# A change to a kernel

A Trainium2 kernel in raw Bass. Each change is traced through the code before it is run; then its result is given, and at the end why.

## The inputs

The reference program's inputs, by name, type and shape:

~~~text
L0_attn_x: float32 [1, 2048, 128]
L0_attn_ln1_w: float32 [128]
L0_attn_mu_r: float32 [128]
L0_attn_mu_k: float32 [128]
L0_attn_mu_v: float32 [128]
L0_attn_mu_w: float32 [128]
L0_attn_mu_g: float32 [128]
L0_attn_Wr: float32 [128, 128]
L0_attn_Wk: float32 [128, 128]
L0_attn_Wv: float32 [128, 128]
L0_attn_Wg: float32 [128, 128]
L0_attn_Wo: float32 [128, 128]
L0_attn_w0: float32 [128]
L0_attn_wA: float32 [128, 64]
L0_attn_wB: float32 [64, 128]
L0_attn_u: float32 [16, 8]
L0_attn_gn_w: float32 [16, 8]
L0_attn_gn_b: float32 [16, 8]
L0_attn_ln2_w: float32 [128]
L0_attn_ffn_w1: float32 [128, 512]
L0_attn_ffn_w2: float32 [512, 128]
L0_ffn_w_switch: float32 [128, 8]
L0_ffn_b_switch: float32 [8]
L0_ffn_w1: float32 [8, 128, 512]
L0_ffn_b1: float32 [8, 512]
L0_ffn_w2: float32 [8, 512, 128]
L0_ffn_b2: float32 [8, 128]
L0_c: float32 [1, 128]
L0_wmod: float32 [128, 768]
L1_attn_in_proj_w: float32 [512, 128]
L1_attn_conv_w: float32 [256, 1, 4]
L1_attn_conv_b: float32 [256]
L1_attn_x_proj_w: float32 [296, 256]
L1_attn_dt_proj_w: float32 [256, 8]
L1_attn_dt_proj_b: float32 [256]
L1_attn_A_log: float32 [256, 16]
L1_attn_D_param: float32 [256]
L1_attn_out_proj_w: float32 [128, 256]
L1_ffn_gate_w: float32 [16, 128]
L1_ffn_expert_bias: float32 [16]
L1_ffn_w_gate: float32 [16, 128, 128]
L1_ffn_w_up: float32 [16, 128, 128]
L1_ffn_w_down: float32 [16, 128, 128]
L1_ffn_shared_gate_w: float32 [128, 128]
L1_ffn_shared_up_w: float32 [128, 128]
L1_ffn_shared_down_w: float32 [128, 128]
L1_c: float32 [1, 128]
L1_wmod: float32 [128, 768]
~~~

## The kernel

This version passes the check below. Parts that the changes do not touch are left out, as marked.

~~~python
import itertools
from contextlib import ExitStack
import concourse.bass as bass
from concourse import mybir
P = 128
T = 2048
N = 512
NCH = T // N
WD_AT = 38600
ARENA_W = WD_AT + 3 * 17 * P
NT = T // P
H, DK = 16, 8
LORA = 64
# ... lines 14 to 19 left out
NS = 16
# ... lines 21 to 27 left out
LAST = NCH - 1
SIDE_STEPS = {"y_copy": ["y_copy_0", "y_copy_1"], "gated": ["gated_0", "gated_1"], "rsF": ["lnF", "rsF"], "turned": ["g_turned"]}
def chain(engine, names, first=NS):
# ... lines 31 to 85 left out
VEC = ["ln1_w", "mu_r", "mu_k", "mu_v", "mu_w", "mu_g", "w0", "u", "gn_w", "gn_b", "ln2_w",
       "c0", "c1", "b_rows", "eps5", "eps6", "two", "one", "x_low", "x_sign", "w_low", "w_sign",
# ... lines 88 to 90 left out
CST = {"head_sum": P, "gn_mean": P, "gn_centre": P, "reduce": 2 * 32, "spread": DK * P}
# ... lines 92 to 98 left out
def columns(widths):
    at, out = 0, {}
    for name, w in widths.items():
# ... lines 102 to 107 left out
    return ([(f"centre{k}", i) for i in range(NCH)] + [(f"var{k}", i) for i in range(NCH)],
            [(f"sq{k}", i) for i in range(NCH)] + each_chunk(f"ln{k}", f"rs{k}"),
            each_chunk(f"norm{k}", f"mod{k}"))
def rmsnorm(k):
    return (each_chunk(f"ms{k}"), [(f"sq{k}", i) for i in range(NCH)] + each_chunk(f"ln{k}", f"rs{k}"),
            each_chunk(f"norm{k}"))
ORDER = [0, 2, 4, 6, 1, 3, 5, 7]
NR = NCH * DK
LAG_R = 9
KV_AHEAD = 4
# ... lines 118 to 123 stand in the diff
           31: [("g_silu", 3)]}
RUK_AT, BONUS_AT, V_LO_AT, SUM_AT = {22: 3}, {27: 3}, {}, {2 * DK - 1: 0, 3 * DK - 1: 1, NR - 2: 2}
for _j in range(LAST):
    _q = _j * DK
    PROJECT_AT.update({_q + max(0, 1 - _j): [("v", _j + 1)], _q + 2: [("lora_a", _j + 1)], _q + 3: [("k", _j + 1)], _q + 4: [("lora_b", _j + 1)],
                       _q + 6: [("r", _j + 1)], _q + 7: [("head_ruk", _j)]})
    COPY_AT.update({_q + 2 - (_j > 0): [("v_copy", _j + 1), ("v_hi", _j + 1)], _q + 3: [("lora_tanh", _j + 1)], _q + 4: [("k_copy", _j + 1)],
                    _q + 5: [("w_exp", _j + 1), ("decay", _j + 1)], _q + 7: [("r_copy", _j + 1)]})
    RUK_AT[_q + 2], BONUS_AT[_q + 7], V_LO_AT[_q + 2 - (_j > 0)] = _j, _j, _j + 1
PROJECT_BANK = {("v", 0): (6, ("lnA", 2)), ("lora_a", 0): (7, ("lnA", 3)), ("k", 0): (4, ("mod_copy", 0)), ("lora_b", 0): (5, ("mod_copy1", 0)), ("r", 0): (0, ("lnB", 0)),
                ("v", 1): (3, ("lnB", 3)), ("v", 2): (3, ("r_copy", 1)), ("v", 3): (3, ("r_copy", 2)),
                ("lora_a", 1): (0, ("r_copy", 0)), ("lora_a", 2): (1, ("lnB", 1)), ("lora_a", 3): (0, ("o", 0)),
                ("g", 0): (3, ("r_copy", 3)), ("g", 1): (3, ("g_silu", 0)), ("g", 2): (3, ("g_silu", 1)), ("g", 3): (3, ("g_silu", 2)), ("head_ruk", 3): (1, ("o", 1))}
for _j in range(LAST):
    PROJECT_BANK.update({("k", _j + 1): (3, ("v_copy", _j + 1)), ("lora_b", _j + 1): (_j % 2, ("lora_tanh", _j + 1)), ("r", _j + 1): (3, ("k_copy", _j + 1)),
                         ("head_ruk", _j): (_j % 2, ("w_exp", _j + 1))})
TAIL_PE = {NR - 1: [("gn_centred", 0), ("gn_centred", 1)], NR: [("gn_centred", 2), ("gn_var", 0)]}
def kv_aside(q):
    return q < NR - 1 and q % DK in (3, 7)
def one(*steps):
    return [(s, 0) for s in steps]
def sequences():
    pe, act, dve, pool = [], [], [], []
    engines = {"pe": pe, "act": act, "dve": dve, "pool": pool}
    def add(to, *parts):
        for part in parts:
            to.extend(part)
# ... lines 151 to 162 stand in the diff
        if kv_aside(q):
            pool.append(kv_name(q))
    for q in range(NR + LAG_R - 1):
        i, k = divmod(q, DK)
        if q < NR:
            pe.append((f"spread{ORDER[k]}", i))
            pe += PROJECT_AT.get(q, [])
            if k == 2:
                act.append(("decay_bank", i))
            if kv_aside(q):
                act.append((f"spread_copy{ORDER[k]}", i))
            for step, j in COPY_AT.get(q, ()):
                act += gates(j) if step == "gn_gates" else [(step, j)]
# ... lines 176 to 181 stand in the diff
                dve.append(("bonus", BONUS_AT[q]))
            pool.append((f"prod{ORDER[k]}", i))
            if q in V_LO_AT:
                pool.append(("v_lo", V_LO_AT[q]))
            if kv_aside(q + KV_AHEAD):
                pool.append(kv_name(q + KV_AHEAD))
            if q in SUM_AT:
                dve.append(("o", SUM_AT[q]))
            if q == F_W_HI_AT:
                act.append(("f_w_hi", 0))
            if q == F_W_LO_AT:
                pool.append(("f_w_lo", 0))
# ... lines 194 to 200 left out
    add(pe, [("gn_var", 1), ("gn_centred", 3), ("gn_var", 2)], wo(0), [("gn_var", 3)], wo(1), one("msC"), wo(2), [("msC", 1)], wo(3), [("msC", 2), ("msC", 3)])
    add(act, [("gn_sq", 0), ("gn_sq", 1), ("gn_sq", 2)], gn_rs(0), gates(LAST), gn_rs(1), [("gn_sq", 3)], gn_rs(2), gn_rs(3), *(rs_c(i) for i in range(NCH)))
    add(dve, one("gn_scaled"), [("o", LAST)], gn_norm(0), [("gn_scaled", 1)], gn_norm(1), one("x1"), [("gn_scaled", 2)], gn_norm(2), [("x1", 1), ("gn_scaled", 3)], gn_norm(3), norm_c(0),
# ... lines 204 to 206 left out
    ln_pe, ln_act, ln_dve = layernorm("D")
    for i in range(NCH + 1):
        if i < NCH:
            pe += [(f"up{f}", i) for f in range(NF)] + ([("centreD", i - 2)] if i >= 2 else [])
            act += [(s, i) for s in ("gelu0", "gelu1", "f_hi0", "gelu2", "f_hi1", "gelu3", "f_hi2", "f_hi3")]
            if i >= 2:
                act.append(("sqD", i - 2))
            pool += [("f_lo0", i), ("f_lo2", i)]
            dve.append(("f_lo1", i))
        if i == NCH:
            pe.append(("varD", 0))
# ... lines 218 to 223 left out
    add(pe, one("router"), [("h_turn", t) for t in range(NT // 2)], one("prefix", "totals"), [("h_turn", t) for t in range(NT // 2, NT)], one("slot_turn"),
        [("dispatch", t) for t in range(SCALE_AT)], one("scale_turn"), [("dispatch", t) for t in range(SCALE_AT, NT)], [("e_up", 0), ("e_up", 1)])
    ln_rs = lambda i: [("lnD", i), ("rsD", i)]
    add(act, ln_rs(0), ln_rs(1), [("sqD", 2), ("sqD", 3)], ln_rs(2), ln_rs(3), [("h_turned", 0), ("h_turned", 1)], one("r_exp"),
        [("h_turned", 2), ("h_turned", 3)], one("slot_row", "scale_row", "buf0"), [("e_relu", 1)])
    add(dve, ln_dve, one(*R_STEPS[:8]), [("h_turned_lo", 0)], one(*R_STEPS[8:]))
    for t in range(NT):
        if t % 4 == 2 and t < NT - 4:
            dve.append(("h_turned_lo", t // 4 + 1))
        dve.append(("onehot", t))
        if t in SCALE_STEPS:
            dve.append((SCALE_STEPS[t], 0))
    add(dve, one("buf1"), [("e_relu", 0)])
# ... lines 237 to 252 left out
    add(act, one("a_exp"), [("sqE", 0)], ln_rs(0), [("sqE", 1), ("modE", 0)], ln_rs(1), xb_copy(0), [("sqE", 2), ("modE", 1)], ln_rs(2), xb_copy(1), [("sqE", 3), ("modE", 2)], ln_rs(3),
        [("modE", 3)], u(0), one("dt_w_hi"), xb_copy(2), raw(0), u(1), xb_copy(3), [("gate0_tanh", 0)], raw(1), u(2), [("gate1_tanh", 0), ("z0_silu", 0)], raw(2),
        [("z1_silu", 0)], u(3), one("bc_mid"), sp(0), sp(1), sp(2), sp(3))
    norm_e = lambda i: [("normE", i)]
    rest = lambda i: [("bc_r1", i), ("dt_parts", i)]
    add(dve, [("kept_x", 0), ("kept_x", 1)], sums(0), places(3), one("xb_zero"), [("kept_x", 2)], sums(1), norm_e(0), [("kept_x", 3)], sums(2), norm_e(1), sums(3), conv(0, 0), norm_e(2), conv(1, 0), norm_e(3),
        conv(0, 1), conv(1, 1), one("dt_w"), conv(0, 2), rest(0), conv(1, 2), conv(0, 3), rest(1), conv(1, 3), one("a_neg", "st_zero"), rest(2), [("dt_hi", LAST), ("dt_parts", LAST)],
# ... lines 260 to 338 left out
def build(nc, X_in, vec_in, core_in, cst_in, wA_in, wmod_in, cstB_in, wB1_in, wB2_in, wC_in, sel_in, wD_in, out):
# ... lines 340 to 354 left out
    with ctx:
# ... lines 356 to 359 left out
        vec_loaded, core_loaded, wmod_loaded, cst_loaded, wa_loaded, cstb_loaded, wb_loaded, wc_loaded, out_stored = map(
            sem, ["vec_loaded", "core_loaded", "wmod_loaded", "cst_loaded", "wa_loaded", "cstb_loaded", "wb_loaded", "wc_loaded", "out_stored"])
# ... lines 362 to 374 left out
        def upto(step, i=0):
            engine, n = count[step, i]
            return finished[engine], n
        def done(step, i=0):
            engine, n = count[step, i]
            assert order[engine].pop(0) == (step, i), (step, i)
            return finished[engine], 1
# ... lines 382 to 391 left out
        core = sb("core", [P, core_n])
# ... lines 393 to 401 left out
        ABASE = sb("abase", [P, DI * NS])
# ... lines 403 to 410 left out
        ps = ctx.enter_context(nc.psum_tensor("ps", [P, 8 * N], f32))
        def col(name):
            k = VEC.index(name)
            return vec[:, k:k + 1]
# ... lines 415 to 419 left out
        def C(name, part=slice(None)):
            a, w = cst_at[name]
            return cst[part, a:a + w]
        def W(name, part=slice(None)):
            a, w = wa_at[name]
            return wA[part, a:a + w]
# ... lines 426 to 433 left out
        S = area(0, DK * SV).rearrange("p (v t) -> p v t", v=DK)
        H1 = wC[:, 0:T + 1]
        M0 = area(2 * 2052, T)
        at = DK * SV
        HLN, M2, K, R, DEC, V, G = (area(at + j * T, T) for j in range(7))
        at += 7 * T
        PR = area(at, 8 * N).rearrange("p (s t) -> p s t", s=8)
        v_parts = over_arena("v_parts", WD_AT, 2 * T, f32r).rearrange("p (s t) -> p s t", s=2)
        KVX = over_arena("kv_aside", WD_AT + 2 * T, 2 * N, f32).rearrange("p (s t) -> p s t", s=2)
        WP = over_arena("folded", WD_AT + 2 * T + 2 * N, 4 * P + LORA, f32)
        wp_at = {name: (k * P, wa_at[w][1]) for k, (name, w) in enumerate((n, MIXED[n][0]) for n in ("v", "k", "r", "g", "lora_a"))}
        TA = over_arena("lora_tanh", WD_AT + 2 * T + 2 * N + 4 * P + LORA, N, f32)
        T1, T2, T3 = K, R, DEC
# ... lines 447 to 455 left out
        spread_r = over_arena("spread_r", at + wa_n + cst_at["spread"][0], DK * P, f32r)
# ... lines 457 to 543 left out
        def ch(buf, i, off=0):
            return buf[:, i * N + off:(i + 1) * N + off]
        def half(h, i, rows=P):
            return ps[0:rows, (4 * h + i) * N:(4 * h + i + 1) * N]
        def bank(b, lo=0, hi=P):
            return ps[lo:hi, b * N:(b + 1) * N]
# ... lines 550 to 558 left out
        def _(sp):
# ... lines 560 to 565 left out
            sp.dma_start(cst, cst_in).then_inc(cst_loaded, 16)
            sp.dma_start(wA, wA_in).then_inc(wa_loaded, 16)
# ... lines 568 to 631 left out
        def _(pe):
# ... lines 633 to 649 left out
                              mtmp[:, 4 + layer:5 + layer], start=True, stop=True)
                last.then_inc(*done(f"mod{layer}"))
            sweep("msB", CORE_("mean"), T2, 0, ["sqB", "normA"])
            def project(name, i):
                b, freed = PROJECT_BANK[name, i]
                pe.wait_ge(*upto(*freed))
                if name == "lora_b":
                    pe.wait_ge(*upto("lora_tanh", i))
                    mm(bank(b), W("wB", slice(0, LORA)), TA[0:LORA], start=True, stop=True).then_inc(*done("lora_b", i))
                elif name == "head_ruk":
# ... lines 660 to 671 stand in the diff
                if i < LAST:
                    pe.wait_ge(*(upto("bonus", LAST), column("scan{}", NR - 5), column("scan{}", NR - 2))[i])
                pe.wait_ge(*upto("o", i))
                mm(bank(CENTRE_BANK[i]), C("gn_centre"), ch(O, i), start=True, stop=True).then_inc(*done("gn_centred", i))
            def gn_var(i):
                pe.wait_ge(*upto("gn_sq", i))
                pe.wait_ge(*(upto("o", LAST) if i == LAST else column("scan{}", (NR - 4, NR - 3, NR - 1)[i])))
                mm(bank(VAR_BANK[i]), C("gn_mean"), ch(T1, i), start=True, stop=True).then_inc(*done("gn_var", i))
            def wo_b(i):
                pe.wait_ge(*upto("gn_b_gate", i))
                pe.wait_ge(*upto("gn_scaled", i))
                mm(bank(CENTRE_BANK[i]), W("Wo"), ch(V, i), start=True, stop=False).then_inc(*done("wo_b", i))
            def wo(i):
                pe.wait_ge(*upto("gn_gate", i))
                mm(bank(CENTRE_BANK[i]), W("Wo"), ch(O, i), start=False, stop=True).then_inc(*done("wo", i))
            def ms_c(i):
                pe.wait_ge(*upto("sqC", i))
                pe.wait_ge(*upto("gn_norm", i))
                mm(bank(VAR_BANK[i]), CORE_("mean"), ch(T2, i), start=True, stop=True).then_inc(*done("msC", i))
            tail = {"gn_centred": gn_centred, "gn_var": gn_var}
            pe.wait_ge(cst_loaded, 16)
            pe.wait_ge(*upto("spread_r"))
            for q in range(NR + LAG_R - 1):
                i, v = q // DK, ORDER[q % DK]
                if q < NR:
                    if q >= 4:
                        pe.wait_ge(*column("spread_copy{}" if kv_aside(q - 4) else "scan{}", q - 4))
                    else:
                        pe.wait_ge(*upto(("k_copy", "w_exp", "v_copy", "lora_tanh")[q]))
                    for part, ready in enumerate(("v_hi", "v_lo")):
                        pe.wait_ge(*upto(ready, i))
                        last = mm(bank(4 + q % 4), spread_r[:, v * P:(v + 1) * P], ch(v_parts[:, part, :], i), start=(part == 0), stop=(part == 1))
                    last.then_inc(*done(f"spread{v}", i))
# ... lines 705 to 1051 left out
        def _(act):
            A = nc.scalar.activation
            def square_of(step, src, dst, waits, i):
                for w in waits:
                    act.wait_ge(*upto(w, i))
                A(ch(dst, i), src, ACT.Square).then_inc(*done(step, i))
            def square(step, src, dst, waits):
                for i in range(NCH):
                    square_of(step, src(i), dst, waits, i)
            def rsqrt_of(k, h, buf, eps, waits, i):
                for w in waits:
                    act.wait_ge(*upto(w, i))
                A(ch(buf, i), half(h, i), ACT.Ln, bias=eps).then_inc(*done(f"ln{k}", i))
                act.wait_ge(*upto(f"ln{k}", i))
                A(ch(buf, i), ch(buf, i), ACT.Exp, scale=-0.5).then_inc(*done(f"rs{k}", i))
            def rsqrt(k, h, buf, eps, waits):
                for i in range(NCH):
                    rsqrt_of(k, h, buf, eps, waits, i)
            def evict(step, h, dst, func, waits, rows=P, scale=1.0):
                for i in range(NCH):
                    for w in waits:
                        act.wait_ge(*upto(w, i))
                    A(ch(dst, i)[0:rows], half(h, i, rows), func, scale=scale).then_inc(*done(step, i))
            nc.scalar.preload_act_table_set("natural_log_exp_and_others")
            act.wait_ge(vec_loaded, 16)
# ... lines 1077 to 1088 stand in the diff
                act.wait_ge(*upto("v_lo", i))
                A(ch(V, i), ch(G, i), ACT.Copy, scale=col("gn_b")).then_inc(*done("gn_b_gate", i))
                act.wait_ge(*upto("gn_b_gate", i))
                A(ch(G, i), ch(G, i), ACT.Copy, scale=col("gn_w")).then_inc(*done("gn_w_gate", i))
            def projected(name, i):
                return bank(PROJECT_BANK[name, i][0])
            def copy_of(step, name, dst, i, func=ACT.Copy):
# ... lines 1096 to 1103 stand in the diff
                    act.wait_ge(*upto("lora_b", i - 1))
                A(TA[0:LORA], projected("lora_a", i)[0:LORA], ACT.Tanh).then_inc(*done("lora_tanh", i))
            def w_exp(i):
                act.wait_ge(*upto("lora_b", i))
                A(ch(DEC, i), projected("lora_b", i), ACT.Exp, bias=col("w0")).then_inc(*done("w_exp", i))
            def decay(i):
                act.wait_ge(*upto("w_exp", i))
# ... lines 1111 to 1124 stand in the diff
                    if i:
                        act.wait_ge(*upto(f"scan{ORDER[-1]}", i - 1))
                    else:
                        act.wait_ge(*upto("lnB", 2))
                    act.wait_ge(*upto("decay", i))
                    A(bank(2), ch(DEC, i), ACT.Copy).then_inc(*done("decay_bank", i))
                if kv_aside(q):
                    act.wait_ge(*upto(f"spread{v}", i))
                    if q >= 2 * KV_AHEAD:
                        act.wait_ge(*column("scan{}", q - 2 * KV_AHEAD))
                    A(KVX[:, (q // KV_AHEAD) % 2, :], bank(4 + q % 4), ACT.Copy).then_inc(*done(f"spread_copy{v}", i))
                if q == SILU_FROM:
                    nc.scalar.preload_act_table_set("silu_and_others")
                for step, j in COPY_AT.get(q, ()):
                    column_work[step](j)
                if q == F_W_HI_AT:
                    act.wait_ge(wa_loaded, 16)
                    A(f_w_parts[0], wA[:, wa_at["w1"][0]:wa_at["w1"][0] + 2 * F], ACT.Copy).then_inc(*done("f_w_hi"))
            nc.scalar.preload_act_table_set("natural_log_exp_and_others")
            def gn_sq(i):
                square_of("gn_sq", bank(CENTRE_BANK[i]), T1, ["gn_centred"], i)
            def gn_rsqrt(i):
                act.wait_ge(*upto("gn_var", i))
                A(ch(T1, i), bank(VAR_BANK[i]), ACT.Ln, bias=col("eps5")).then_inc(*done("gn_ln", i))
                act.wait_ge(*upto("gn_ln", i))
                A(ch(T1, i), ch(T1, i), ACT.Exp, scale=-0.5).then_inc(*done("gn_rs", i))
                act.wait_ge(*upto("gn_rs", i))
                A(ch(T3, i), ch(T1, i), ACT.Square).then_inc(*done("gn_rs2", i))
            def sq_c(i):
                square_of("sqC", ch(HLN, i), T2, ["x1"], i)
            def rsqrt_c(i):
                b = bank(VAR_BANK[i])
                act.wait_ge(*upto("msC", i))
                A(b, b, ACT.Ln, bias=col("eps6")).then_inc(*done("lnC", i))
                act.wait_ge(*upto("lnC", i))
                A(b, b, ACT.Exp, scale=-0.5).then_inc(*done("rsC", i))
# ... lines 1161 to 1171 left out
            nc.scalar.preload_act_table_set("gelu_and_others")
# ... lines 1173 to 1177 left out
            def f_hi(f, i):
# ... lines 1179 to 1181 left out
                A(f_parts[0][:, f, :], GEL[:, f, :], ACT.Copy).then_inc(*done(f"f_hi{f}", i))
            for i in range(NCH):
# ... lines 1184 to 1188 left out
                if i >= 2:
                    square_of("sqD", half(0, i - 2), TB, ["centreD"], i - 2)
            nc.scalar.preload_act_table_set("natural_log_exp_and_others")
            rsqrt_of("D", 1, TB, col("eps5"), ["varD"], 0)
            rsqrt_of("D", 1, TB, col("eps5"), ["varD"], 1)
            square_of("sqD", half(0, 2), TB, ["centreD"], 2)
            square_of("sqD", half(0, 3), TB, ["centreD"], 3)
            for i in range(2, NCH):
                rsqrt_of("D", 1, TB, col("eps5"), ["varD"], i)
            def h_turned(q):
                act.wait_ge(*upto("h_turn", 4 * q + 3))
                A(ch(HT[:, 0, :], q), half(1, q), ACT.Copy).then_inc(*done("h_turned", q))
# ... lines 1201 to 1203 left out
            A(small(1), small(0), ACT.Exp).then_inc(*done("r_exp"))
# ... lines 1205 to 1207 left out
            A(TOKEN_ROW[0], bank(1, 0, NT)[:, 2 * P:3 * P], ACT.Copy).then_inc(*done("slot_row"))
            act.wait_ge(*upto("scale_turn"))
            A(TOKEN_ROW[1], bank(2, 0, NT)[:, 2 * P:3 * P], ACT.Copy).then_inc(*done("scale_row"))
            act.wait_ge(*upto("dispatch", NT - 1))
            A(BUF[:, 0:N], bank(0), ACT.Copy).then_inc(*done("buf0"))
# ... lines 1213 to 1220 left out
            for e in range(E0):
                act.wait_ge(*upto("y_sum", e))
                A(YB[:, 0, e, :], Y32[:, e % 2, :], ACT.Copy).then_inc(*done("y_hi", e))
# ... lines 1224 to 1228 left out
            def xb_copy(i):
                for c in range(DI):
                    act.wait_ge(*upto(f"xb{c}", i))
                    A(XBP[:, c, i * N + 3:(i + 1) * N + 3], half(1 - c, i), ACT.Copy).then_inc(*done(f"xb{c}_copy", i))
                    A(half(1 - c, i), half(1 - c, i), ACT.Identity, scale=col(f"cw{c}_{KC - 1}"), bias=col(f"cb{c}")).then_inc(*done(f"xb{c}_scaled", i))
            def mod_e(i):
                act.wait_ge(*upto("normE", i))
                A(ch(HC, i), ch(HC, i), ACT.Identity, scale=modcol(1, CA), bias=modcol(1, SA)).then_inc(*done("modE", i))
            a0 = VEC.index("A0_0")
            A(ABASE[:], vec[:, a0:a0 + DI * NS], ACT.Exp).then_inc(*done("a_exp"))
# ... lines 1239 to 1249 left out
            def proj_out(i):
                act.wait_ge(*upto("bc", i))
                A(ch(BC, i), half(1, i, BC3), ACT.Copy, scale=col("b_rows")[0:BC3]).then_inc(*done("bc_hi", i))
                A(ch(DT_HI, i), half(1, i)[DT3], ACT.Copy, scale=col("x_sign")[DT3]).then_inc(*done("dt_hi", i))
# ... lines 1254 to 1260 left out
            def bc_mid(i):
                act.wait_ge(*upto("bc_r1", i))
                A(ch(BC, i)[0:64], ch(R1, i)[0:64], ACT.Copy).then_inc(*done("bc_mid", i))
            def gate_tanh(c, i):
                act.wait_ge(*upto(f"gate{c}", i))
                A(ch(DTG[:, c, :], i), half(c, 0) if i == 0 else bank(2 + c), ACT.Tanh, scale=0.5).then_inc(*done(f"gate{c}_tanh", i))
                if i:
                    act.wait_ge(*upto(f"gate{c}_tanh", i))
                    A(ch(DTG[:, c, :], i), ch(DTG[:, c, :], i), ACT.Identity, bias=col("two")).then_inc(*done(f"gate{c}_two", i))
            def softplus(i):
                for c in range(DI):
                    act.wait_ge(*upto(f"dt{c}", i))
                    A(step_size(c, i), dt_bank(c, i), ACT.Softplus, bias=col(f"dt_b{c}")).then_inc(*done(f"sp_{c}", i))
            def z_parts(c, i):
                act.wait_ge(*upto(f"z{c}", i))
                A(ZT[c, i], bank(2 + c), ACT.Tanh, scale=0.5).then_inc(*done(f"z{c}_tanh", i))
                A(ch(Z[:, c, :], i), bank(2 + c), ACT.Copy, scale=0.5).then_inc(*done(f"z{c}_half", i))
                act.wait_ge(*upto(f"z{c}_tanh", i))
                A(ZT[c, i], ZT[c, i], ACT.Identity, bias=col("one")).then_inc(*done(f"z{c}_one", i))
            u(0)
            act.wait_ge(wc_loaded, 32)
            A(DT_WHI, WC_("dtp")[DT3], ACT.Copy, scale=col("w_sign")[DT3]).then_inc(*done("dt_w_hi"))
# ... lines 1283 to 1302 left out
            def rs_f(i):
# ... lines 1304 to 1306 left out
                A(ch(TF, i), bank(2 * (i % 2)), ACT.Ln, bias=col("eps5")).then_inc(*done("lnF", i))
                act.wait_ge(*upto("lnF", i))
                A(ch(TF, i), ch(TF, i), ACT.Exp, scale=-0.5).then_inc(*done("rsF", i))
                if i == NCH - 1:
                    nc.scalar.preload_act_table_set("silu_and_others")
            def y_copy(i):
                for c in range(DI):
                    act.wait_ge(*upto(f"y{NS - 1}_{c}", i))
                    A(ch(U[:, c, :], i), bank(c + 2 * (i % 2)), ACT.Copy).then_inc(*done(f"y_copy_{c}", i))
            def gam(i):
                act.wait_ge(*upto("m_out", i))
                A(GAM(i), bank(2 * (i % 2)), ACT.Copy, scale=modcol(1, GA)).then_inc(*done("gam", i))
            def mod_f(i):
                act.wait_ge(*upto("normF", i))
                A(ch(HD, i), ch(HD, i), ACT.Identity, scale=modcol(1, CB), bias=modcol(1, SB_)).then_inc(*done("modF", i))
            def g_act(i):
                act.wait_ge(*upto("g_router", i))
                if i < LAST:
                    A(scores(i, 0), scores(i, 1), ACT.Exp, scale=-1.0).then_inc(*done("g_act", i))
                    act.wait_ge(*upto("g_act", i))
                    A(scores(i, 1), scores(i, 0), ACT.Identity, bias=col("one")).then_inc(*done("g_one", i))
                else:
                    A(scores(i, 0), scores(i, 1), ACT.Tanh, scale=0.5).then_inc(*done("g_act", i))
            def x_hi(i):
                act.wait_ge(*upto("modF", i))
                A(ch(x_parts[:, 0, :], i), ch(HD, i), ACT.Copy).then_inc(*done("x_hi", i))
            act.wait_ge(*upto("a_neg"))
            def decays(q):
# ... lines 1335 to 1338 left out
                for c in range(DI):
# ... lines 1340 to 1343 left out
                    A(bank(6 + c), ch(DTG[:, c, :], i), ACT.Exp,
                      scale=ABASE[:, c * NS + n:c * NS + n + 1]).then_inc(*done(f"dec{n}_{c}", i))
                if q in MID_AT:
                    bc_mid(MID_AT[q])
            def split(k):
# ... lines 1349 to 1351 left out
                A(w_parts[0][:, wd_part(k), :], raw_part(k), ACT.Copy).then_inc(*done("w_hi", k))
            def turned(i):
# ... lines 1354 to 1356 left out
                A(WT[i], bank(TURN_BANK[i], 0, E1), ACT.Copy).then_inc(*done("g_turned", i))
# ... lines 1358 to 1366 left out
            def gate_copy(m):
# ... lines 1368 to 1372 left out
                A(GATED[k], bank(5), ACT.Copy).then_inc(*done(f"hg_copy{e}", i))
# ... lines 1374 to 1378 left out
            nc.scalar.preload_act_table_set("silu_and_others")
            def h_hi(q):
# ... lines 1381 to 1386 left out
                A(H_HI[q % H_PARTS], HW[q % H_RING], ACT.Copy).then_inc(*done(f"h_hi{e}", i))
# ... lines 1388 to 1404 left out
        def _(dve):
            tt, ts, stt = nc.vector.tensor_tensor, nc.vector.tensor_scalar, nc.vector.scalar_tensor_tensor
            red = nc.vector.tensor_reduce
            dve.wait_ge(*upto("c_exp"))
            ts(mtmp[:, 2:4], mtmp[:, 0:2], 1.0, None, ALU.add).then_inc(*done("c_one"))
# ... lines 1410 to 1412 left out
            tt(mtmp[:, 4:6], mtmp[:, 0:2], vec[:, VEC.index("c0"):VEC.index("c1") + 1], ALU.mult).then_inc(*done("c_silu"))
            nc.vector.memset(S[:, :, 0:1], 0.0).then_inc(*done("s_zero"))
            def norm_of(k, h, dst, buf, layer, scale, shift, i):
                dve.wait_ge(*upto(f"rs{k}", i))
                tt(ch(dst, i), half(h, i), ch(buf, i), ALU.mult).then_inc(*done(f"norm{k}", i))
                dve.wait_ge(*upto(f"norm{k}", i))
                ts(ch(dst, i), ch(dst, i), modcol(layer, scale), modcol(layer, shift), ALU.mult, ALU.add).then_inc(*done(f"mod{k}", i))
            def norm(k, h, dst, buf, layer, scale, shift):
                for i in range(NCH):
                    norm_of(k, h, dst, buf, layer, scale, shift, i)
            def norm_a(i):
                dve.wait_ge(*upto("rsA", i))
                tt(ch(HLN, i), half(0, i), ch(T1, i), ALU.mult).then_inc(*done("normA", i))
            def mod_a(i):
                dve.wait_ge(*upto("normA", i))
                ts(ch(HLN, i), ch(HLN, i), modcol(0, CA), modcol(0, SA), ALU.mult, ALU.add).then_inc(*done("modA", i))
            m3 = mod[:].rearrange("p (k s) -> p k s", s=3)
            g3, a3, s3 = (mtmp[:, 8 + 4 * k:12 + 4 * k] for k in range(3))
# ... lines 1431 to 1433 left out
            def mod_plus(layer, copied, plus_one):
                dve.wait_ge(*upto(copied))
                ts(m3[:, 2 * layer:2 * layer + 2, 1], m3[:, 2 * layer:2 * layer + 2, 1], 1.0, None, ALU.add).then_inc(*done(plus_one))
            norm_a(0)
            norm_a(1)
            mod_copy(0, "mod_copy")
            mod_plus(0, "mod_copy", "mod_ca")
            dve.wait_ge(*upto("mod_ca"))
            mod_a(0)
            mod_a(1)
# ... lines 1444 to 1457 stand in the diff
            dve.wait_ge(*upto("mod_abs"))
            ts(a3, a3, GATE_FLOOR, None, ALU.max).then_inc(*done("mod_floor"))
# ... lines 1460 to 1465 stand in the diff
                stt(ch(M2, i), ch(R, i), col("u"), ch(K, i), ALU.mult, ALU.mult).then_inc(*done("ruk", i))
            def bonus(i):
                dve.wait_ge(*upto("head_ruk", i))
                tt(ch(BONUS, i), bank(PROJECT_BANK["head_ruk", i][0]), ch(V, i), ALU.mult).then_inc(*done("bonus", i))
            def kv(q):
                i, v = q // DK, ORDER[q % DK]
                dve.wait_ge(*upto(f"spread{v}", i))
                if q % DK == 0:
                    dve.wait_ge(*upto("k_copy", i))
                tt(bank(4 + q % 4), bank(4 + q % 4), ch(K, i), ALU.mult).then_inc(*done(f"kv{v}", i))
            def o(i):
# ... lines 1477 to 1482 stand in the diff
                    kv(q + 1)
                if kv_aside(q):
                    dve.wait_ge(*upto("decay_bank", i))
                if q % DK == 0:
                    dve.wait_ge(*upto("decay", i))
# ... lines 1488 to 1493 stand in the diff
                    bonus(BONUS_AT[q])
                if q in SUM_AT:
                    o(SUM_AT[q])
            def gn_scaled(i):
                dve.wait_ge(*upto("gn_rs", i))
                stt(ch(O, i), bank(CENTRE_BANK[i]), -0.5, ch(T1, i), ALU.mult, ALU.mult).then_inc(*done("gn_scaled", i))
            def gn_norm(i):
                b = bank(VAR_BANK[i])
                dve.wait_ge(*upto("gn_rs2", i))
                stt(b, b, EPS_GN, ch(T3, i), ALU.add, ALU.mult).then_inc(*done("gn_err", i))
                dve.wait_ge(*upto("gn_err", i))
                stt(ch(O, i), b, -3.0, ch(O, i), ALU.add, ALU.mult).then_inc(*done("gn_norm", i))
            def x1(i):
                dve.wait_ge(*upto("wo", i))
                tt(ch(HLN, i), bank(CENTRE_BANK[i]), ch(HLN, i), ALU.add).then_inc(*done("x1", i))
            def norm_c(i):
                b = bank(VAR_BANK[i])
                dve.wait_ge(*upto("rsC", i))
                stt(ch(M0, i), ch(HLN, i), col("ln2_w"), b, ALU.mult, ALU.mult).then_inc(*done("normC", i))
                stt(ch(f_x_parts[:, 0, :], i), ch(HLN, i), col("ln2_w"), b, ALU.mult, ALU.mult).then_inc(*done("f_x_hi", i))
# ... lines 1514 to 1530 left out
            def f_lo(f, i):
# ... lines 1532 to 1534 left out
                tt(f_parts[1][:, f, :], GEL[:, f, :], f_parts[0][:, f, :].bitcast(f32), ALU.subtract).then_inc(*done(f"f_lo{f}", i))
            for i in range(NCH + 1):
                if i < NCH:
                    f_lo(1, i)
                if i:
                    b = half(0, i - 1)
                    dve.wait_ge(*upto("down3", i - 1))
                    tt(b, b, ch(HLN, i - 1), ALU.add).then_inc(*done("ffn_sum", i - 1))
# ... lines 1543 to 1545 left out
                    stt(ch(X, i - 1), b, modcol(0, GA), ch(X, i - 1), ALU.mult, ALU.add).then_inc(*done("x_attn", i - 1))
# ... lines 1547 to 1561 left out
            step("r_logit", tt, flat(0), ps[:, 0:NT * E0], CB_("b_switch"), ALU.add, waits=[("router",)])
            step("r_max", red, MX, L_, AX, ALU.max)
            step("r_hit", tt, RK_, L_, bcast(MX, E0), ALU.is_equal)
            step("r_rank", tt, flat(4), flat(4), CB_("rank"), ALU.mult)
            step("r_best", red, BEST, RK_, AX, ALU.max)
            step("r_oh", tt, OH_, CB_("rank").rearrange("p (t e) -> p t e", e=E0), bcast(BEST, E0), ALU.is_equal)
            step("r_shift", tt, L_, L_, bcast(MX, E0), ALU.subtract)
            step("r_base", ts, BASE, BEST, -float(CAP), float(E0 * CAP), ALU.mult, ALU.add)
            def h_turned_lo(i):
                dve.wait_ge(*upto("h_turned", i))
                tt(ch(HT[:, 1, :], i), half(1, i), ch(HT[:, 0, :], i).bitcast(f32), ALU.subtract).then_inc(*done("h_turned_lo", i))
            h_turned_lo(0)
            step("r_cum", nc.vector.tensor_tensor_scan, flat(5), CB_("seg"), bank(2)[:, 0:P], 0.0, ALU.mult, ALU.add, waits=[("totals",)])
            step("r_pos", tt, RK_, bank(1)[:, 0:P].rearrange("p (t e) -> p t e", e=E0), flat(5).rearrange("p (e t) -> p t e", e=E0), ALU.add)
# ... lines 1576 to 1593 left out
            for t in range(NT):
# ... lines 1595 to 1598 left out
                ts(OH1[:, t % 2, :], CB_("iota"), SLOT[:, t:t + 1], None, ALU.is_equal).then_inc(*done("onehot", t))
# ... lines 1600 to 1610 left out
            def place(e, i):
# ... lines 1612 to 1614 left out
                ts(place_of(i)[:, e, :], ch(SLB, i), CB_("iota_p")[:, e:e + 1], None, ALU.is_equal).then_inc(*done(f"place{e}", i))
            e_relu(0)
            for e in range(E0):
                for j in range(3):
                    if j == 2:
# ... lines 1620 to 1622 left out
                        tt(Y32[:, e % 2, :], bank(2 + e % 2)[:, 0:P], CB_("b2")[:, e * P:(e + 1) * P], ALU.add).then_inc(*done("y_sum", e))
# ... lines 1624 to 1627 left out
                tt(YB[:, 1, e, :], Y32[:, e % 2, :], YB[:, 0, e, :].bitcast(f32), ALU.subtract).then_inc(*done("y_lo", e))
            def kept_x(i):
                dve.wait_ge(slots_loaded[i], 16)
                stt(ch(HB, i), ch(SLB, i), 0.5, ch(HB, i), ALU.is_lt, ALU.mult).then_inc(*done("kept_x", i))
            def moe_sums(i):
                dve.wait_ge(*upto("kept_x", i))
                dve.wait_ge(*upto(f"combine{E0 - 1}", i))
                tt(ch(HB, i), half(0, i), ch(HB, i), ALU.add).then_inc(*done("moe_sum", i))
                dve.wait_ge(*upto("moe_sum", i))
                dve.wait_ge(scales_loaded[i], 16)
                stt(ch(HB, i), ch(HB, i), modcol(0, GB), ch(SCB, i), ALU.mult, ALU.mult).then_inc(*done("moe_scaled", i))
            def norm_e(i):
                dve.wait_ge(*upto("rsE", i))
                tt(ch(HC, i), half(1, i), ch(TE, i), ALU.mult).then_inc(*done("normE", i))
            def bc_r1(i):
                dve.wait_ge(*upto("bc_hi", i))
                tt(ch(R1, i)[0:BC3], half(1, i, BC3), ch(BC, i), ALU.subtract).then_inc(*done("bc_r1", i))
            def dt_parts(i):
                dve.wait_ge(*upto("dt_hi", i))
                stt(ch(DT_X, i), half(1, i)[DT3], col("x_low")[DT3], ch(DT_HI, i), ALU.mult, ALU.subtract).then_inc(*done("dt_parts", i))
            def rest(i):
                bc_r1(i)
                dt_parts(i)
# ... lines 1651 to 1678 left out
            stt(DT_W, WC_("dtp")[DT3], col("w_low")[DT3], DT_WHI, ALU.mult, ALU.subtract).then_inc(*done("dt_w"))
# ... lines 1680 to 1686 left out
            ts(ABASE[:], ABASE[:], -0.5, None, ALU.mult).then_inc(*done("a_neg"))
# ... lines 1688 to 1690 left out
            ts(ch(DT_HI, LAST), half(1, LAST)[DT3], col("x_sign")[DT3], None, ALU.mult).then_inc(*done("dt_hi", LAST))
            dt_parts(LAST)
            for c in range(DI):
                dve.wait_ge(*upto(f"sp_{c}", 0))
                stt(ch(DTG[:, c, :], 0), ch(DTG[:, c, :], 0), 2.0, step_size(c, 0), ALU.add, ALU.mult).then_inc(*done(f"dtg_{c}", 0))
            ts(ch(BC, LAST), half(1, LAST, BC3), col("b_rows")[0:BC3], None, ALU.mult).then_inc(*done("bc_hi", LAST))
# ... lines 1697 to 1707 left out
            def x_mamba(i):
                dve.wait_ge(*upto("m_out", i))
                stt(ch(X, i), bank(2 * (i % 2)), modcol(1, GA), ch(X, i), ALU.mult, ALU.add).then_inc(*done("x_mamba", i))
            def norm_f(i):
                dve.wait_ge(*upto("rsF", i))
                tt(ch(HD, i), bank(2 * (i % 2) + 1), ch(TF, i), ALU.mult).then_inc(*done("normF", i))
            def gated(i):
                for c in range(DI):
                    dve.wait_ge(*upto(f"y{NS - 1}_{c}", i))
                    tt(ch(U[:, c, :], i), bank(c + 2 * (i % 2)), ch(Z[:, c, :], i), ALU.mult).then_inc(*done(f"gated_{c}", i))
# ... lines 1718 to 1733 left out
            def gate_score(i):
# ... lines 1735 to 1737 left out
                else:
                    dve.wait_ge(*upto("g_act", i))
                    ts(scores(i, 0), scores(i, 0), 0.5, 0.5, ALU.mult, ALU.add).then_inc(*done("g_half", i))
            def gate_top(i):
                dve.wait_ge(*upto("g_score" if i < LAST else "g_half", i))
                tt(SELECT(i), scores(i, 0), WC_("g_bias"), ALU.add).then_inc(*done("g_sel", i))
# ... lines 1744 to 1750 left out
            def gate_weight(i):
                total, inverse = gate_bank(i, 224, 228), INVERSE(i)
                dve.wait_ge(*upto(f"g_taken{NT // NCH - 1}", i))
                stt(scores(i, 2), LEFT(i), TAKEN, scores(i, 0), ALU.is_equal, ALU.mult).then_inc(*done("g_pick", i))
# ... lines 1755 to 1759 left out
                stt(WEIGHT(i).rearrange("p (t e) -> p t e", e=E1), scores3(i, 2), ROUTE_SCALE, bcast(inverse, E1), ALU.mult, ALU.mult).then_inc(*done("g_w", i))
# ... lines 1761 to 1770 left out
            def x_out(i):
                dve.wait_ge(*upto(f"hd{E1}", i))
                dve.wait_ge(*upto("x_mamba", i))
                stt(ch(X, i), bank(hd_bank(i)), modcol(1, GB), ch(X, i), ALU.mult, ALU.add).then_inc(*done("x_out", i))
            for q in range(TURNS):
# ... lines 1776 to 1783 left out
                tt(bank(6 + k) if e < E1 else HW[q % H_RING], bank(6 + k), gate, ALU.mult).then_inc(*done(f"hh{e}", i))
                if e < E1:
                    dve.wait_ge(*upto(f"hh{e}", i))
                    r = i * E1 + e
                    dve.wait_ge(row_loaded[r % W_SLOTS], 16 * (r // W_SLOTS + 1))
                    tt(HW[q % H_RING], bank(6 + k), ROW[r % W_SLOTS], ALU.mult).then_inc(*done(f"hw{e}", i))
                if i and e == LAG_E + 1:
                    x_out(i - 1)
            x_out(NCH - 1)
        @block.gpsimd
# ... lines 1794 to 1812 stand in the diff
                kv = KVX[:, (q // KV_AHEAD) % 2, :]
                mul(kv, kv, ch(K, i)).then_inc(*done(f"kv{v}", i))
            for q in range(KV_AHEAD):
                if kv_aside(q):
                    kv_product(q)
            for q in range(NR):
                i, v = q // DK, ORDER[q % DK]
                pool.wait_ge(*upto(f"scan{v}", i))
                if q >= 8:
                    pool.wait_ge(*column("reduce{}", q - 8))
# ... lines 1823 to 1825 left out
                if q in V_LO_AT:
                    v_lo(V_LO_AT[q])
                if kv_aside(q + KV_AHEAD):
                    kv_product(q + KV_AHEAD)
                if q == F_W_LO_AT:
                    pool.wait_ge(*upto("f_w_hi"))
                    nc.gpsimd.tensor_tensor(f_w_parts[1], wA[:, wa_at["w1"][0]:wa_at["w1"][0] + 2 * F], f_w_parts[0].bitcast(f32), ALU.subtract).then_inc(*done("f_w_lo"))
            def gn_gate(i):
                pool.wait_ge(*upto("gn_norm", i))
                pool.wait_ge(*upto("gn_w_gate", i))
                mul(ch(O, i), ch(O, i), ch(G, i)).then_inc(*done("gn_gate", i))
            for i in range(NCH):
                gn_gate(i)
            for i in range(NCH):
                pool.wait_ge(*upto("f_x_hi", i))
                pool.wait_ge(*upto("normC", i))
                nc.gpsimd.tensor_tensor(ch(f_x_parts[:, 1, :], i), ch(M0, i), ch(f_x_parts[:, 0, :], i).bitcast(f32), ALU.subtract).then_inc(*done("f_x_lo", i))
            for i in range(NCH):
                for f in (0, 2):
# ... lines 1845 to 1847 left out
                    nc.gpsimd.tensor_tensor(f_parts[1][:, f, :], GEL[:, f, :], f_parts[0][:, f, :].bitcast(f32), ALU.subtract).then_inc(*done(f"f_lo{f}", i))
# ... lines 1849 to 1851 left out
            def bc_lo(i):
                pool.wait_ge(*upto("bc_mid", i))
                nc.gpsimd.tensor_tensor(ch(BC, i)[0:32], ch(R1, i)[0:32], ch(BC, i)[0:32], ALU.subtract).then_inc(*done("bc_lo", i))
# ... lines 1855 to 1883 left out
            def x_lo(i):
                pool.wait_ge(*upto("x_hi", i))
                nc.gpsimd.tensor_tensor(ch(x_parts[:, 1, :], i), ch(HD, i), ch(x_parts[:, 0, :], i).bitcast(f32), ALU.subtract).then_inc(*done("x_lo", i))
            def split(k):
                pool.wait_ge(*upto("w_hi", k))
                nc.gpsimd.tensor_tensor(w_parts[1][:, wd_part(k), :], raw_part(k), w_parts[0][:, wd_part(k), :].bitcast(f32),
                                        ALU.subtract).then_inc(*done("w_lo", k))
# ... lines 1891 to 1913 left out
            for q in range(TURNS):
# ... lines 1915 to 1921 left out
                nc.gpsimd.tensor_tensor(H_LO[q % H_PARTS], HW[q % H_RING], H_HI[q % H_PARTS].bitcast(f32),
                                        ALU.subtract).then_inc(*done(f"h_lo{e}", i))
        assert not any(order.values()), {k: v[:3] for k, v in order.items()}
def kernel(**inputs):
# ... lines 1926 to 1959 left out
    for c in range(DI):
        part = slice(c * P, (c + 1) * P)
# ... lines 1962 to 1965 left out
    for name, part in ("x", 1), ("w", 2):
# ... lines 1967 to 1974 left out
    spread = np.zeros((P, DK, P), np.float32)
# ... lines 1976 to 1983 left out
    core = np.concatenate([c[n].astype(np.float32) for n in CORE], 1)
# ... lines 1985 to 2000 left out
    for name, v in arrays.items():
        arrays[name] = v = np.ascontiguousarray(v)
        aps.append(nc.dram_tensor(f"in_{name}", v.shape, mybir.dt.from_np(v.dtype), kind="ExternalInput").ap())
# ... lines 2004 to 2007 left out
~~~

## The check

Each version is built for the chip and then run in the instruction-level simulator with its race detector on. The run must end, and the outputs must be finite and agree with the reference within bounds. A version can fail by a data race, a semaphore race, a deadlock, NaN or inf, wrong values, a read of memory that it has not written, or a refusal by the build. The simulator fills memory that was never written with NaN and refuses most reads of bytes that still belong to an earlier tile.

## Change 1, to the kernel above

~~~diff
--- before.py
+++ after.py
@@ -118,6 +118,7 @@
 CENTRE_BANK, VAR_BANK, SUM_BANK = (1, 2, 6, 0), (4, 5, 7, 3), (0, 1, 0, 3)
 F_W_HI_AT, F_W_LO_AT = 9, 10
 SILU_FROM = 24
+FIRST_MIX = {"v": 0, "lora_a": 1, "k": 2}
 MIXED = {"v": ("Wv", "mu_v"), "lora_a": ("wA", "mu_w"), "k": ("Wk", "mu_k"), "r": ("Wr", "mu_r"), "g": ("Wg", "mu_g")}
 PROJECT_AT = {0: [("r", 0)], 1: [("v", 1)], 24: [("g", 0)], 25: [("head_ruk", 3)], 26: [("g", 1)], 28: [("g", 2)], 30: [("g", 3)]}
 COPY_AT = {1: [("r_copy", 0)], 25: [("g_silu", 0)], 26: [("gn_gates", 0)], 27: [("g_silu", 1)], 28: [("gn_gates", 1)], 29: [("g_silu", 2)], 30: [("gn_gates", 2)],
@@ -151,12 +152,12 @@
     ln_pe, ln_act, ln_dve = layernorm("A")
     rm_pe, rm_act, rm_dve = rmsnorm("B")
     add(pe, ln_pe, one("mod0", "mod1"), rm_pe, one("v", "lora_a", "k", "lora_b"))
-    add(act, one("c_exp"), ln_act, rm_act[:3], rm_act[NCH:NCH + 2], rm_act[3:4], rm_act[NCH + 2:NCH + 6], one("v_copy", "v_hi"), rm_act[NCH + 6:],
-        one("lora_tanh", "k_copy", "w_exp", "decay"))
+    add(act, one("c_exp"), ln_act, rm_act[:LAST], [("lnB", 0), ("rsB", 0), ("lnB", 1), ("rsB", 1), ("lnB", 2), ("lnB", 3)], one("v_hi", "lora_tanh", "k_copy"), [("rsB", 2)],
+        one("w_exp", "decay", "v_copy"), [("rsB", 3)])
     add(dve, one("c_one", "c_recip", "c_silu", "s_zero", "normA"), [("normA", 1)], one("mod_copy", "mod_ca", "modA"), [("modA", 1), ("normA", 2), ("modA", 2), ("normA", 3), ("modA", 3)],
-        one("mod_copy1"), rm_dve, one("mod_ca1", "mod_sign", "mod_sign2", "mod_abs", "mod_floor", "mod_gate"))
-    add(pool, one("h1_zero"), *(one(f"fold_{name}", f"rest_{name}") for name in MIXED), one("spread_r", "v_lo"))
-    dve.append(("kv0", 0))
+        [("sqB", 3)], one("mod_copy1", "mod_ca1", "mod_sign", "normB", "xx", "mix_v", "mix_lora_a", "mix_k"), [("normB", 1)], one("mod_sign2", "mod_abs", "mod_floor", "mod_gate", "v_lo"))
+    add(pool, one("h1_zero", "spread_r", *(f"fold_{name}" for name in MIXED), "rest_r", "rest_g", *(f"rest_{name}" for name in FIRST_MIX)))
+    dve += [("kv0", 0), ("normB", 2)]
     kv_name = lambda q: (f"kv{ORDER[q % DK]}", q // DK)
     gates = lambda i: [("gn_b_gate", i), ("gn_w_gate", i)]
     for q in range(KV_AHEAD):
@@ -176,6 +177,8 @@
             if q + 1 < NR and not kv_aside(q + 1):
                 dve.append(kv_name(q + 1))
             dve.append((f"scan{ORDER[k]}", i))
+            if q == 1:
+                dve.append(("normB", 3))
             if q in RUK_AT:
                 dve.append(("ruk", RUK_AT[q]))
             if q in BONUS_AT:
@@ -660,12 +663,16 @@
                     pe.wait_ge(*upto("ruk", i))
                     mm(bank(b), C("head_sum"), ch(M2, i), start=True, stop=True).then_inc(*done("head_ruk", i))
                 else:
+                    a, w = wp_at[name]
+                    if i == 0 and name in FIRST_MIX:
+                        pe.wait_ge(*upto(f"mix_{name}"))
+                        mm(bank(b)[0:w], W(MIXED[name][0]), ch(G, FIRST_MIX[name]), start=True, stop=True).then_inc(*done(name, i))
+                        return
                     pe.wait_ge(*upto("normB", i))
                     pe.wait_ge(*upto(f"rest_{name}"))
-                    a, w = wp_at[name]
                     mm(bank(b)[0:w], W(MIXED[name][0]), ch(H1, i, 1), start=True, stop=False)
                     mm(bank(b)[0:w], WP[:, a:a + w], ch(H1, i), start=False, stop=True).then_inc(*done(name, i))
-            pe.wait_ge(*upto("h1_zero"))
+            pe.wait_ge(wa_loaded, 16)
             for name in ("v", "lora_a", "k", "lora_b"):
                 project(name, 0)
             def gn_centred(i):
@@ -1077,12 +1084,20 @@
             A(mtmp[:, 0:2], vec[:, VEC.index("c0"):VEC.index("c1") + 1], ACT.Exp, scale=-1.0).then_inc(*done("c_exp"))
             square("sqA", lambda i: half(0, i), T1, ["centreA"])
             rsqrt("A", 1, T1, col("eps5"), ["varA"])
-            for i in range(NCH - 1):
+            def ln_b(i):
+                act.wait_ge(*upto("msB", i))
+                A(ch(T2, i), half(0, i), ACT.Ln, bias=col("eps6")).then_inc(*done("lnB", i))
+            def rs_b(i):
+                act.wait_ge(*upto("lnB", i))
+                A(ch(T2, i), ch(T2, i), ACT.Exp, scale=-0.5).then_inc(*done("rsB", i))
+            for i in range(LAST):
                 square_of("sqB", ch(HLN, i), T2, ["modA"], i)
-            rsqrt_of("B", 0, T2, col("eps6"), ["msB"], 0)
-            square_of("sqB", ch(HLN, LAST), T2, ["modA"], LAST)
-            for i in range(1, LAST):
-                rsqrt_of("B", 0, T2, col("eps6"), ["msB"], i)
+            for i in range(2):
+                ln_b(i)
+                rs_b(i)
+            ln_b(2)
+            ln_b(LAST)
+            nc.scalar.preload_act_table_set("exp_and_others")
             def gn_gates(i):
                 act.wait_ge(*upto("g_silu", i))
                 act.wait_ge(*upto("bonus", i))
@@ -1096,8 +1111,8 @@
                 act.wait_ge(*upto(name, i))
                 A(ch(dst, i), projected(name, i), func).then_inc(*done(step, i))
             def v_hi(i):
-                act.wait_ge(*upto("v_copy", i))
-                A(ch(v_parts[:, 0, :], i), ch(V, i), ACT.Copy).then_inc(*done("v_hi", i))
+                act.wait_ge(*upto("v_copy" if i else "v", i))
+                A(ch(v_parts[:, 0, :], i), ch(V, i) if i else projected("v", 0), ACT.Copy).then_inc(*done("v_hi", i))
             def lora_tanh(i):
                 act.wait_ge(*upto("lora_a", i))
                 if i:
@@ -1111,14 +1126,15 @@
                 A(ch(DEC, i), ch(DEC, i), ACT.Exp, scale=-1.0).then_inc(*done("decay", i))
             column_work = {"v_copy": lambda i: copy_of("v_copy", "v", V, i), "k_copy": lambda i: copy_of("k_copy", "k", K, i), "r_copy": lambda i: copy_of("r_copy", "r", R, i),
                            "g_silu": lambda i: copy_of("g_silu", "g", G, i, ACT.Silu), "v_hi": v_hi, "lora_tanh": lora_tanh, "w_exp": w_exp, "decay": decay, "gn_gates": gn_gates}
-            copy_of("v_copy", "v", V, 0)
             v_hi(0)
-            rsqrt_of("B", 0, T2, col("eps6"), ["msB"], LAST)
-            nc.scalar.preload_act_table_set("exp_and_others")
             lora_tanh(0)
             copy_of("k_copy", "k", K, 0)
+            rs_b(2)
             w_exp(0)
             decay(0)
+            act.wait_ge(*upto("v_lo"))
+            copy_of("v_copy", "v", V, 0)
+            rs_b(LAST)
             for q in range(NR):
                 i, v = q // DK, ORDER[q % DK]
                 if q % DK == 2:
@@ -1444,14 +1460,22 @@
             for i in (2, 3):
                 norm_a(i)
                 mod_a(i)
+            dve.wait_ge(*upto("modA", LAST))
+            tt(ch(T2, LAST), ch(HLN, LAST), ch(HLN, LAST), ALU.mult).then_inc(*done("sqB", LAST))
             mod_copy(1, "mod_copy1")
+            mod_plus(1, "mod_copy1", "mod_ca1")
+            ts(g3, m3[:, :, 2], 0.0, None, ALU.is_ge).then_inc(*done("mod_sign"))
             def norm_b(i):
                 dve.wait_ge(*upto("rsB", i))
                 stt(ch(H1, i, 1), ch(HLN, i), col("ln1_w"), ch(T2, i), ALU.mult, ALU.mult).then_inc(*done("normB", i))
-            for i in range(NCH):
-                norm_b(i)
-            mod_plus(1, "mod_copy1", "mod_ca1")
-            ts(g3, m3[:, :, 2], 0.0, None, ALU.is_ge).then_inc(*done("mod_sign"))
+            norm_b(0)
+            dve.wait_ge(*upto("h1_zero"))
+            dve.wait_ge(*upto("normB"))
+            tt(ch(G, LAST), ch(H1, 0), ch(H1, 0, 1), ALU.subtract).then_inc(*done("xx"))
+            dve.wait_ge(*upto("xx"))
+            for name, part in FIRST_MIX.items():
+                stt(ch(G, part), ch(G, LAST), col(MIXED[name][1]), ch(H1, 0, 1), ALU.mult, ALU.add).then_inc(*done(f"mix_{name}"))
+            norm_b(1)
             dve.wait_ge(*upto("mod_sign"))
             ts(s3, g3, 2.0, -1.0, ALU.mult, ALU.add).then_inc(*done("mod_sign2"))
             stt(a3, m3[:, :, 2], -1.0, m3[:, :, 2], ALU.mult, ALU.max).then_inc(*done("mod_abs"))
@@ -1460,6 +1484,8 @@
             dve.wait_ge(*upto("mod_floor"))
             tt(m3[:, :, 2], s3, a3, ALU.mult).then_inc(*done("mod_gate"))
             dve.wait_ge(*upto("mod_gate"))
+            dve.wait_ge(*upto("v_hi"))
+            tt(ch(v_parts[:, 1, :], 0), bank(PROJECT_BANK["v", 0][0]), ch(v_parts[:, 0, :], 0).bitcast(f32), ALU.subtract).then_inc(*done("v_lo"))
             def ruk(i):
                 dve.wait_ge(*upto("r_copy", i))
                 dve.wait_ge(*upto("k_copy", i))
@@ -1477,6 +1503,7 @@
                 dve.wait_ge(*upto(f"reduce{ORDER[-1]}", i))
                 tt(ch(O, i), bank(SUM_BANK[i]), ch(BONUS, i), ALU.add).then_inc(*done("o", i))
             kv(0)
+            norm_b(2)
             for q in range(NR):
                 i, v = q // DK, ORDER[q % DK]
                 if q + 1 < NR and not kv_aside(q + 1):
@@ -1488,6 +1515,8 @@
                 dve.wait_ge(*upto(f"kv{v}", i))
                 nc.vector.tensor_tensor_scan(S[:, v, i * N + 1:(i + 1) * N + 1], *((bank(2), KVX[:, (q // KV_AHEAD) % 2, :]) if kv_aside(q) else (ch(DEC, i), bank(4 + q % 4))),
                                              S[:, v, i * N:i * N + 1], ALU.mult, ALU.add).then_inc(*done(f"scan{v}", i))
+                if q == 1:
+                    norm_b(LAST)
                 if q in RUK_AT:
                     ruk(RUK_AT[q])
                 if q in BONUS_AT:
@@ -1794,19 +1823,26 @@
         def _(pool):
             mul = lambda o, a, b: nc.gpsimd.tensor_tensor(o, a, b, ALU.mult)
             nc.gpsimd.memset(H1[:, 0:1], 0.0).then_inc(*done("h1_zero"))
+            pool.wait_ge(cst_loaded, 16)
+            nc.gpsimd.tensor_scalar(spread_r, C("spread"), 1.0, None, ALU.mult).then_inc(*done("spread_r"))
             pool.wait_ge(vec_loaded, 16)
             pool.wait_ge(wa_loaded, 16)
             for name, (w, mu) in MIXED.items():
                 a, n = wp_at[name]
                 nc.gpsimd.tensor_scalar(WP[:, a:a + n], W(w), col(mu), None, ALU.mult).then_inc(*done(f"fold_{name}"))
+            def rest(name):
+                a, n = wp_at[name]
+                w = W(MIXED[name][0])
                 pool.wait_ge(*upto(f"fold_{name}"))
-                nc.gpsimd.tensor_tensor(W(w), W(w), WP[:, a:a + n], ALU.subtract).then_inc(*done(f"rest_{name}"))
-            pool.wait_ge(cst_loaded, 16)
-            nc.gpsimd.tensor_scalar(spread_r, C("spread"), 1.0, None, ALU.mult).then_inc(*done("spread_r"))
+                nc.gpsimd.tensor_tensor(w, w, WP[:, a:a + n], ALU.subtract).then_inc(*done(f"rest_{name}"))
+            rest("r")
+            rest("g")
+            pool.wait_ge(*upto("k"))
+            for name in FIRST_MIX:
+                rest(name)
             def v_lo(i):
                 pool.wait_ge(*upto("v_hi", i))
                 nc.gpsimd.tensor_tensor(ch(v_parts[:, 1, :], i), ch(V, i), ch(v_parts[:, 0, :], i).bitcast(f32), ALU.subtract).then_inc(*done("v_lo", i))
-            v_lo(0)
             def kv_product(q):
                 i, v = q // DK, ORDER[q % DK]
                 pool.wait_ge(*upto(f"spread_copy{v}", i))
~~~

### Trace

1. Diff in order.
- FIRST_MIX maps v, lora_a, k to chunks 0, 1, 2 of G.
- `sequences()`: ACT, DVE and pool lists reordered; `normB` 2 follows `kv0`, `normB` 3 follows the scan of q=1.
- `project`: three chunk-0 products become one matmul each from G. PE's `h1_zero` wait becomes `wa_loaded`.
- ACT: sqB 3 leaves, all `lnB` come early, the exp table set loads after them, `v_hi` 0 reads bank 6, `v_copy` 0 comes last behind `v_lo`, and rsB 2 and 3 are delayed.
- DVE: gains sqB 3, xx, three mix steps and `v_lo` 0 (bank 6 to v_parts).
- Pool: `spread_r` comes first, then all folds, then rests. The rests of v, lora_a and k follow PE `k`. `v_lo` 0 is removed.

2. Do the emission orders match the `done` assert?
- ACT list: sqB 0..2, lnB0, rsB0, lnB1, rsB1, lnB2, lnB3, v_hi, lora_tanh, k_copy, rsB2, w_exp, decay, v_copy, rsB3. The code emits `square_of` three times, the loop of two, `ln_b(2)`, `ln_b(LAST)`, `v_hi(0)`, `lora_tanh(0)`, k_copy, `rs_b(2)`, `w_exp(0)`, `decay(0)`, v_copy, `rs_b(LAST)`. Equal.
- DVE list: modA 3, sqB 3, mod_copy1, mod_ca1, mod_sign, normB 0, xx, three mixes, normB 1, mod_sign2, mod_abs, mod_floor, mod_gate, v_lo, kv0, normB 2. The code order is the same. At q=1 both put normB 3 after the scan and before ruk.
- Pool: h1_zero, spread_r, five folds, rest_r, rest_g, rest_v, rest_lora_a, rest_k. The dictionary order of FIRST_MIX gives the same, and the kv products follow.
- Step 3 can therefore treat the counts as true.

3. Is the new arithmetic the same? The old form is (W − mu·W)ᵀx + (mu·W)ᵀx_prev. New: xx = `ch(H1, 0) - ch(H1, 0, 1)` = prev − x, and mix = xx·mu + x, multiplied by the unreduced W. The results are equal, provided W is still original. Pool rewrites W in `rest`. Before rest_v stands `pool.wait_ge(*upto("k"))`, and PE emits v, lora_a, k in that order. The count at k includes all three, and the skill page on TensorE says matmuls complete in program order. W for r and g is not used in a mix. The hazard is closed.

4. Is the data for PE there? W comes by DMA, and PE now waits `wa_loaded` at 16, the full count. The mix tile is covered by `upto("mix_v")` and its like. H1 column 0 is read by xx after `dve.wait_ge(*upto("h1_zero"))`, and H1 columns 1..512 after `upto("normB")`. PE reads column 0 again for r 0; it waits `rest_r`, whose pool count exceeds that of h1_zero, so that increment is included. Fold results for r, lora_a and later are covered by the rest waits.

5. Who else holds G? xx goes to chunk 3 and the mixes to chunks 0, 1, 2, which are disjoint. `upto("xx")` covers the read after write. Printed users of G are g_silu from column 25 and the gates, all behind PE products later than `k`. Layouts that may alias G are left out. Whatever PE read for mod0 and mod1 is finished, since xx follows normB 0, which follows rsB 0, msB 0 and thus PE mod1.

6. T2 is R, T1 is K. Could r_copy 0 overwrite T2 chunk 0 while normB 0 reads it? PE `r` waits normB 0 and r_copy waits `r`. Chunk 2: r_copy 2 follows project r 2, which waits normB 2; likewise chunk 3. k_copy 0 overwrites T1 chunk 0; its last reader normA 0 precedes mix_k on DVE. sqB 3 writes T2 chunk 3 after `upto("modA", LAST)`, PE msB 3 waits sqB through its table entry, and lnB 3 waits msB 3 before overwriting it.

7. Bank 6 now has three readers. v_hi (ACT) waits `v`; v_lo (DVE) waits `v_hi`; v_copy (ACT) waits `v_lo`. The two engines never read bank 6 together, which the skill page on PSUM would call a collision. PE overwrites bank 6 at q=2 after `upto("v_copy")`, which lies behind v_lo. Bank 4 at q=0 waits k_copy, bank 5 at q=1 waits w_exp, bank 7 at q=3 waits lora_tanh. While v_lo reads bank 6, ACT may read banks 7, 4 and 5, which are different banks.

8. Banks 0..3: lnB 0..3 read them. r 0 goes to bank 0 after lnB 0. Project v 1 at q=1 takes bank 3 after lnB 3. decay_bank 0 writes bank 2 after lnB 2. All three waits name a step that still exists and still reads that bank.

9. Does the late v_copy reach its readers? V chunk 0 is read by bonus 0, behind head_ruk 0, whose bank waits on w_exp 1, an ACT count beyond v_copy 0. gn_b_gate is on ACT behind bonus. The spread matmuls read v_parts: `v_hi` and `v_lo` of chunk 0 are both awaited by engine-specific counts, the latter now DVE's.

10. Operands of v_lo: one PSUM input (bank 6), one SBUF input, output f32r in SBUF; no GpSimd access to PSUM. mix outputs and weights are plain f32 and `bank(b)[0:w]` keeps 64 rows for lora_a. Each is a legal DVE form.

11. Deadlock? Chain: normB 0 → xx → mix → PE v, lora_a, k → ACT v_hi, lora_tanh, k_copy. DVE then needs rsB 1 (early) and v_hi, and gives v_lo. ACT rsB 2, w_exp (needs lora_b: lora_tanh and mod_copy1), decay, then v_copy needs v_lo, which is reachable. PE q=0 needs v_lo and k_copy. DVE kv0 needs spread0; normB 2 needs rsB 2, already independent. PE r 0 needs rest_r. At q=1, v 1 needs normB 1 and rest_v, which needs PE k. DVE q=1: kv of q=2 needs spread at q=2, which needs v_copy; normB 3 needs rsB 3, right after v_copy. First need for normB 2 is q=8, for normB 3 is q=16. No cycle appears.

12. Tables: every Ln of B precedes `preload_act_table_set("exp_and_others")`; after it come Copy, Tanh, Exp. The skill page on ScalarE lists exp and tanh in that set and copy as filler in every set.

13. spread_r moved ahead of the folds: it waits `cst_loaded` itself, and PE still waits `upto("spread_r")`. Middle columns, for instance q=10, use untouched `v_copy` → `v_hi` → pool `v_lo` with i=1..3, and the last column q=31 is unchanged.

14. Weighing: no fault found. The riskiest access is the in-place rewrite of W by rest_v against the mix matmuls, closed by `pool.wait_ge(*upto("k"))`; next is bank 6, closed by `act.wait_ge(*upto("v_lo"))`. What remains is hidden aliasing of G. The forecast is a pass.

Verdict before the run: it passes the check (chance of passing: 88 in 100).

### Result

The version passed the check. It also gave the right result on a Trainium2 chip.

## Why change 1 passed

A near version failed with a data race:

~~~text
PsumBankConflict: PSUM bank conflict (core 0): Activation READ(ps) and the earlier DVE READ(ps) both use PSUM bank 6, partitions 0-31, and nothing orders them: the earlier instruction is DVE instruction #29 and engine Activation is only synchronized with DVE instructions through #23.
Prior Instruction I-4384 : DVE TensorTensor wait:S[act_done]>=23 out=[dt.float32r@v_parts_set+2048:[[4096, 128], [1, 512]]] in=[dt.float32@ps_set+3072:[[4096, 128], [1, 512]], dt.float32@v_parts_set:[[4096, 128], [1, 512]]] op=AluOpType.subtract  update:S[dve_done]++1
[cut]
~~~

From that version to this one:

~~~diff
--- before.py
+++ after.py
@@ -1133,4 +1133,5 @@
             w_exp(0)
             decay(0)
+            act.wait_ge(*upto("v_lo"))
             copy_of("v_copy", "v", V, 0)
             rs_b(LAST)
~~~

The riskiest place is bank 6. The change gives the chunk-0 `v` product three readers there: `v_hi` on ACT, `v_lo` on DVE (formerly on pool from `ch(V, i)`), then `v_copy` on ACT. The rule comes from the skill page on PSUM: two engines may not access one bank and quadrant at once, reads against reads included. `dve.wait_ge(*upto("v_hi"))` orders the first pair, and `act.wait_ge(*upto("v_lo"))` the second.

The near version lacks only that second wait. Its message names DVE #29, reading `ps` at element 3072, and 3072 / 512 is bank 6. Counting the DVE list makes #29 `v_lo`, and its `act_done>=23` is `v_hi`. #23 is `mix_k`, to which ACT is tied through PE's `k`, awaited before `k_copy`. So ACT's read, by the order of the lines `v_copy`, could meet `v_lo`. The message does not print the ACT instruction, but the differing line stands directly before that copy.

PE's overwrite of bank 6 at q=2 waits `v_copy`, which now also lies behind `v_lo`. The rewrite of W stays behind the mixed products by `pool.wait_ge(*upto("k"))`. The version also gave the right result on a chip.

The trace in hindsight. Step 7 decided it: it names the three readers of bank 6, applies the read-against-read rule and quotes both waits. The near version's message confirms that the second wait is needed. One slip: step 1 says "`v_copy` 0 comes last behind `v_lo`", but `rs_b(LAST)` follows it; step 2 lists the order correctly. Step 11's counts hold: `v` 2 is projected at q=8 and `v` 3 at q=16. Step 5 left the aliasing of G to unprinted layout lines. The pass and the chip result show no visible harm from it, though no run singles it out.

To carry over. When a step moves to another engine and reads a PSUM bank directly, check that every other engine's read of that bank and quadrant, before and after it, is ordered by a semaphore, even if all accesses are reads.
